# A change to a kernel

A Trainium2 kernel in Tile for eight cores. Each change is traced through the code before it is run; then its result is given, and at the end why.

## The inputs

From the reference program:

~~~python
kernel_name = 'mk_vit_tower_postln_d1_tok_img256_r4_00addf'
~~~

The reference program's inputs, by name, type and shape, before any split over the cores:

~~~text
x: bfloat16 [4, 64, 128, 64]
L0_tok_W: bfloat16 [64, 1152]
L0_attn_Wq: bfloat16 [64, 64]
L0_attn_bq: bfloat16 [64]
L0_attn_Wk: bfloat16 [64, 64]
L0_attn_bk: bfloat16 [64]
L0_attn_Wv: bfloat16 [64, 64]
L0_attn_bv: bfloat16 [64]
L0_attn_Wo: bfloat16 [64, 64]
L0_attn_bo: bfloat16 [64]
L0_ffn_sW1: bfloat16 [64, 64]
L0_ffn_sb1: bfloat16 [64]
L0_ffn_sW2: bfloat16 [64, 128]
L0_ffn_sb2: bfloat16 [128]
L0_ffn_sW3: bfloat16 [128, 64]
L0_ffn_sb3: bfloat16 [64]
L0_ffn_eW1: bfloat16 [4, 64, 128]
L0_ffn_eb1: bfloat16 [4, 128]
L0_ffn_eW2: bfloat16 [4, 128, 64]
L0_ffn_eb2: bfloat16 [4, 64]
L0_ffn_eW3: bfloat16 [4, 64, 64]
L0_ffn_eb3: bfloat16 [4, 64]
L0_ffn_gW: bfloat16 [64, 4]
L0_ffn_gb: bfloat16 [4]
~~~

## The kernel

This version passes the check below. Parts that the changes do not touch are left out, as marked.

~~~python
import numpy as np
import ml_dtypes
import concourse.bass as bass
from concourse import mybir
F32 = mybir.dt.float32
BF = mybir.dt.bfloat16
I32 = mybir.dt.int32
AF = mybir.ActivationFunctionType
OP = mybir.AluOpType
AX = mybir.AxisListType
ET = mybir.EngineType
GROUPS = [list(range(8))]
SAFE = int(np.float32((4 * 36) ** 2).view(np.int32))
NC = 1248
def input_shard_spec():
    return {"x": (("core_a", "core_b"), None, None, "hbm")}
def _consts():
    c = np.zeros((128, NC), np.float32)
    c[:, 0:128] = np.eye(128)
    for q in range(2):
        r = slice(64 * q, 64 * q + 64)
        cen = np.eye(64) - 1.0 / 64
        c[r, 128 + 64 * q : 192 + 64 * q] = 1.0 / 64
        c[r, 256:320] = cen
        c[r, 320 + 64 * q : 384 + 64 * q] = cen
    f = np.arange(9)[:, None]
    l = np.arange(16)[None, :]
    ang = 2 * np.pi * f * l / 16
    d = np.concatenate([np.cos(ang), -np.sin(ang)], 0) / 4
    for g in range(4):
        c[18 * g : 18 * g + 18, 743 + 16 * g : 759 + 16 * g] = d
    for h in range(4):
        for e in range(16):
            c[16 * h + e, 464 + 32 * h + e] = 1
            c[32 * h + e, 736 + h] = 1
        c[32 * h + 16 : 32 * h + 18, 740] = 1
        c[32 * h : 32 * h + 32, 741 + h % 2] = 1
    c[0:64, 592:656] = np.eye(64)
    c[0:64, 656:720] = np.eye(64)
    t = np.where(np.arange(4)[None, :] < np.arange(4)[:, None], -1e-37, 0.0)
    t[np.arange(4), np.arange(4)] = 3e38
    c[:, 720:736] = t.reshape(1, 16)
    return c.astype(ml_dtypes.bfloat16)
def kernel(tc, ins, outs):
    nc = tc.nc
    out = outs[0]
    x = ins["x"]
    g_ = lambda n: ins["L0_" + n][(slice(None),) * len(ins["L0_" + n].shape)]
    cdram = nc.inline_tensor(_consts(), name="vt_consts")
    with (
        tc.sbuf_pool(name="sb", bufs=1) as sb,
        tc.sbuf_pool(name="wk", bufs=2) as wk,
        tc.sbuf_pool(name="pt", bufs=3) as ptp,
        tc.psum_pool(name="psS", bufs=2) as psS,
        tc.psum_pool(name="psA", bufs=2) as psA,
        tc.psum_pool(name="psM", bufs=2) as psM,
        nc.allow_non_contiguous_dma(reason="small weight layouts"),
        nc.allow_low_precision(reason="bf16 operands"),
        tc.manual_schedule(engines={ET.PE, ET.Activation, ET.DVE, ET.Pool}),
    ):
        mm = nc.tensor.matmul
        nc.scalar.preload_act_table_set("natural_log_exp_and_others")
        Wt = sb.tile([128, 16, 64], BF, name="Wt")
        wr = g_("tok_W").rearrange("(g o) (r c) -> g r o c", g=4, c=64)
        xt = sb.tile([128, 72, 32], BF, name="xt")
        cst = sb.tile([128, NC], BF, name="cst")
        wq = sb.tile([64, 3, 64], BF, name="wq")
        bcol = sb.tile([64, 4], BF, name="bcol")
        col = lambda nm: g_(nm).rearrange("(c u) -> c u", u=1)
        for g in range(4):
            (nc.sync, nc.scalar)[g % 2].dma_start(out=Wt[18 * g : 18 * g + 18], in_=wr[g])
        nc.gpsimd.dma_start(out=cst[:, 464:807], in_=cdram[:, 464:807])
        dft = cst[0:72, 743:807]
        for g in range(2):
            nc.sync.dma_start(out=xt[64 * g : 64 * g + 64, 0:64, :], in_=x[0, :, 64 * g : 64 * g + 64, :])
        nc.gpsimd.dma_start(out=bcol[:, 0:1], in_=col("attn_bq"))
        nc.gpsimd.dma_start(out=bcol[:, 1:2], in_=col("attn_bk"))
        for k, nm in enumerate(("attn_Wq", "attn_Wk", "attn_Wv")):
            nc.sync.dma_start(out=wq[:, k], in_=g_(nm)[:, :])
        bvb = sb.tile([128, 64], BF, name="bvb")
        nc.gpsimd.dma_start(out=bvb[:], in_=g_("attn_bv").partition_broadcast(128))
        nc.gpsimd.dma_start(out=bcol[:, 2:3], in_=col("attn_bo"))
        nc.sync.dma_start(out=cst[:, 0:448], in_=cdram[:, 0:448])
        warm = sb.tile([128, 512], BF, name="warm")
        nc.vector.memset(warm[:], 0.0)
        ident = cst[:, 0:128]
        VAR = cst[:, 128:256]
        CEN = cst[:, 256:320]
        CENB = cst[:, 320:448]
        EH = cst[0:64, 464:592]
        E2 = cst[0:64, 592:720]
        EYE = cst[0:64, 592:656]
        TIE = cst[:, 720:736]
        SEL = cst[:, 736:740]
        eps = sb.tile([128, 1], F32, name="eps")
        nc.vector.memset(eps[:], 1e-5)
        ones = sb.tile([128, 128], BF, name="ones")
# ... lines 98 to 100 left out
        pair, other = pid // 2, (pid + 1) % 2
        U = [sb.tile([128, 8, 32], BF, name=f"U{b}") for b in range(2)]
        wo = sb.tile([64, 4, 32], BF, name="wo")
        nc.gpsimd.memset(wo[:], 0.0)
        V = [sb.tile([128, 2, 2, 4, 32], BF, name=f"V{s}") for s in range(2)]
        for s in range(2):
            nc.gpsimd.memset(V[s][:], 1.0)
        nc.sync.dma_start(out=wo[:, :, 0:16], in_=g_("attn_Wo").rearrange("o (h d) -> o h d", h=4))
        gW = sb.tile([128, 2, 2, 4], BF, name="gW")
        eW1 = sb.tile([128, 2, 4, 128], BF, name="eW1")
        sW1 = sb.tile([128, 2, 64], BF, name="sW1")
        sW2 = sb.tile([128, 2, 128], BF, name="sW2")
        W3 = sb.tile([128, 5, 64], BF, name="W3")
        gb = sb.tile([128, 2, 2, 4], BF, name="gb")
        b1r = sb.tile([4, 128], BF, name="b1r")
        b2r = sb.tile([2, 128], BF, name="b2r")
        sb2r = sb.tile([1, 128], BF, name="sb2r")
        b3 = sb.tile([1, 6, 64], BF, name="b3")
        eW2 = sb.tile([128, 4, 64], BF, name="eW2")
        for t in (W3, gW, gb, eW1, sW1, sW2, *U):
            nc.gpsimd.memset(t[:], 0.0)
        lo, hi = slice(0, 64), slice(64, 128)
        for e in range(2):
            nc.sync.dma_start(
                out=W3[64 * e : 64 * e + 64, e:4:2, :], in_=g_("ffn_eW3").rearrange("(p e) h o -> e h p o", p=2)[e]
            )
        nc.sync.dma_start(out=W3[:, 4, :], in_=g_("ffn_sW3")[:, :])
        nc.sync.dma_start(out=b3[:, 0:4, :], in_=g_("ffn_eb3").rearrange("(u e) o -> u e o", u=1))
        nc.sync.dma_start(out=b3[:, 4, :], in_=g_("ffn_sb3").rearrange("(u e) -> u e", u=1))
        nc.sync.dma_start(out=gW[lo, 0, 0, :], in_=g_("ffn_gW")[:, :])
        nc.sync.dma_start(out=gb[0:1, 0, 0, :], in_=g_("ffn_gb").rearrange("(u e) -> u e", u=1))
        nc.sync.dma_start(out=eW1[lo, 0], in_=g_("ffn_eW1").rearrange("e f h -> f e h"))
        nc.sync.dma_start(out=sW1[lo, 0, :], in_=g_("ffn_sW1")[:, :])
        nc.sync.dma_start(out=bcol[:, 3:4], in_=col("ffn_sb1"))
        nc.sync.dma_start(out=b1r[:], in_=g_("ffn_eb1"))
        nc.sync.dma_start(out=b2r[:], in_=g_("ffn_eb2").rearrange("(p e) h -> p (e h)", p=2))
        nc.sync.dma_start(out=sb2r[:], in_=g_("ffn_sb2").rearrange("(u e) -> u e", u=1))
        nc.sync.dma_start(out=eW2[:], in_=g_("ffn_eW2").rearrange("e h g -> h e g"))
        nc.sync.dma_start(out=sW2[lo, 0, :], in_=g_("ffn_sW2")[:, :])
        pwarm = psS.tile([128, 2, 512], F32, name="S")
        def fill(k, n=512, dst=None):
            for _ in range(k):
                mm(dst or pwarm[:, 0, 0:n], lhsT=warm[:, 0:128], rhs=warm[:, 0:n], start=True, stop=True)
        fill(6)
        Weff = sb.tile([128, 16, 64], BF, name="Weff")
        pw = [psM.tile([128, 512], F32, name="m") for _ in range(2)]
        for oo in range(16):
            for d in range(2):
                mm(
                    pw[oo // 8][64 * d : 64 * d + 64, oo % 8 * 64 : oo % 8 * 64 + 64],
                    lhsT=Wt[0:72, oo, :],
                    rhs=dft,
                    start=True,
                    stop=True,
                )
        fill(2)
        wv_out = Weff[:].rearrange("p l (g o) -> p o g l", g=4)
        for k in range(2):
            src = pw[k][:].rearrange("p (o g l) -> p o g l", o=8, g=4)
            (nc.vector.tensor_copy, nc.scalar.copy)[k](wv_out[:, 8 * k : 8 * k + 8], src)
        nc.vector.tensor_copy(xt[0:64, 64:72, :], xt[64:128, 0:8, :])
        nc.vector.tensor_copy(xt[64:128, 64:72, :], xt[64:128, 63:64, :].to_broadcast([64, 8, 32]))
        ph = [psA.tile([128, 512], F32, name="acc") for g in range(2)]
        for l in range(16):
            for q in range(2):
                for g in range(2):
                    t0 = l + 8 * q
                    mm(
                        ph[g][64 * q : 64 * q + 64, 0:128],
                        lhsT=Weff[64 * g : 64 * g + 64, l, :],
                        rhs=xt[64 * g : 64 * g + 64, t0 : t0 + 49 : 16, :],
                        start=l == 0,
                        stop=l == 15,
                    )
        pT = psS.tile([128, 2, 512], F32, name="S")
        for q in range(2):
            r = slice(64 * q, 64 * q + 64)
            mm(pT[r, 0, 0:128], lhsT=wq[:, 0], rhs=EH, start=True, stop=True)
            mm(pT[r, 0, 128:256], lhsT=wq[:, 1], rhs=EH, start=True, stop=True)
            mm(pT[r, 0, 256:320], lhsT=wq[:, 2], rhs=EYE, start=True, stop=True)
        mm(pT[:, 0, 384:385], lhsT=EH, rhs=bcol[:, 0:1], start=True, stop=True)
        mm(pT[:, 0, 385:386], lhsT=EH, rhs=bcol[:, 1:2], start=True, stop=True)
        mm(pT[:, 0, 386:387], lhsT=E2, rhs=bcol[:, 2:3], start=True, stop=True)
        WT = sb.tile([128, 384], BF, name="WT")
        nc.scalar.copy(WT[:, 0:320], pT[:, 0, 0:320])
        bqk = sb.tile([128, 7], F32, name="bqk")
        WqT, WkT, WvT, WoT = WT[:, 0:128], WT[:, 128:256], WT[:, 256:320], WT[:, 320:384]
        fill(2)
        hc = sb.tile([128, 32, 2, 4], BF, name="hc")
        hr = sb.tile([128, 32, 2, 4], BF, name="hr")
        for g in range(2):
            src = ph[g][:, 0:128].rearrange("p (m v) -> p m v", m=4)
            nc.vector.tensor_scalar(hc[:, :, g].rearrange("p v m -> p m v"), src, 1e4, -1e4, OP.min, OP.max)
        nc.vector.tensor_copy(bqk[:, 0:3], pT[:, 0, 384:387])
        nc.vector.tensor_copy(bqk[:, 5:7], cst[:, 741:743])
        nc.vector.tensor_tensor(bqk[:, 3:5], bqk[:, 5:7], bqk[:, 0:1].to_broadcast([128, 2]), OP.mult)
        nc.vector.tensor_tensor(bqk[:, 1:2], bqk[:, 1:2], cst[:, 740:741], OP.add)
        for g in range(2):
            src = ph[g][:, 0:128].rearrange("p (m v) -> p m v", m=4)
            nc.scalar.activation(hr[:, :, g].rearrange("p v m -> p m v"), src, AF.Identity, bias=bqk[:, 2:3])
        hcf = hc[:].rearrange("p v g m -> p (v g m)")
        hrf = hr[:].rearrange("p v g m -> p (v g m)")
        hall = sb.tile([128, 8, 256], BF, name="hall")
        with tc.collective(replica_groups=GROUPS, shared_outs=[hall[:]], sems=1) as cc:
            (recv,) = cc.sems
            inc = cc.remote_dma_broadcast_einops(hall[:], hcf, remote_sem=recv, repeat="R p f -> S p R f")
            cc.wait_inc(recv, inc, acquire=[hall[:]])
        QT = sb.tile([128, 2, 2, 2, 128], BF, name="QT")
        KT = [sb.tile([128, 2, 2, 128], BF, name=f"KT{s}") for s in range(2)]
        def project(w, h, tile_view):
            for q in range(2):
                mm(tile_view(q), lhsT=w[64 * q : 64 * q + 64, :], rhs=h[64 * q : 64 * q + 64, :], start=True, stop=True)
        acc = [psA.tile([128, 512], F32, name="acc"), None]
        pq = psS.tile([128, 2, 512], F32, name="S")
        pk = [psM.tile([128, 256], F32, name="m") for q in range(2)]
        project(WqT, hcf[:, 0:128], lambda q: pq[:, q, 0:128])
        project(WkT, hcf, lambda q: pk[q][:])
        qb = sb.tile([128, 2, 2, 128], BF, name="qb")
        def mask_q(b):
            for i in range(2):
                nc.vector.tensor_scalar(QT[:, i, b], qb[:, b], bqk[:, 5 + i : 6 + i], None, OP.mult)
        def queries_b():
            pb = [psM.tile([128, 128], F32, name="m") for q in range(2)]
            project(WqT, hcf[:, 128:256], lambda q: pb[q][:])
            for q in range(2):
                nc.vector.tensor_scalar(qb[:, 1, q], pb[q][:], bqk[:, 0:1], None, OP.add)
        def evac_k(s, q, src):
            nc.vector.tensor_scalar(
                KT[s][:, :, q, :], src.rearrange("p (b t) -> p b t", b=2), bqk[:, 1:2], None, OP.add
            )
        nc.scalar.activation(qb[:, 0], pq[:, :, 0:128], AF.Identity, bias=bqk[:, 0:1])
        evac_k(0, 0, pk[0][:])
        mask_q(0)
        def project_v(s, h):
            pv = [psM.tile([128, 2, 64], F32, name="m") for q in range(2)]
            for q in range(2):
                for b in range(2):
                    r = slice(64 * q, 64 * q + 64)
                    mm(pv[q][:, b], lhsT=h[r, b * 128 : b * 128 + 128], rhs=WvT[r, :], start=True, stop=True)
            for q in range(2):
                nc.vector.tensor_tensor(
                    V[s][:, q, :, :, 0:16],
                    pv[q][:].rearrange("p b (h d) -> p b h d", h=4),
                    bvb[:].rearrange("p (h d) -> p h d", h=4).unsqueeze(1).to_broadcast([128, 2, 4, 16]),
                    OP.add,
                )
        def scores(S, b, s, q, kb, i):
            for j in range(2):
                r = slice(64 * j, 64 * j + 64)
                mm(
                    S[:, j, i * 256 : i * 256 + 256],
                    lhsT=KT[s][r, kb, q, :],
                    rhs=QT[r, i, b].rearrange("p q t -> p (q t)"),
                    start=True,
                    stop=True,
                )
        def av(acc, P, s, q, kb, heads, first, last):
            for h in heads:
                mm(
                    acc[32 * h : 32 * h + 32, 0:256],
                    lhsT=V[s][:, q, kb, h, :],
                    rhs=P[:, h // 2, (h % 2) * 256 : (h % 2) * 256 + 256],
                    start=first,
                    stop=last,
                )
        TILES = [(s, q, kb) for s in range(2) for q in range(2) for kb in range(2)]
        def new_s(b, t):
            S = psS.tile([128, 2, 512], F32, name="S")
            scores(S, b, *TILES[t], 0)
            return S
        def do_exp(S, between=None):
            P = ptp.tile([128, 2, 512], BF, name="P")
            for c in (slice(0, 256), slice(256, 512)) if between else (slice(0, 512),):
                nc.scalar.activation(P[:, :, c], S[:, :, c], AF.Exp, scale=0.25)
                if between:
                    between.pop(0)()
            return P
        flat = out.rearrange("b t o -> (b t o)").rearrange("(r b p f) -> b p r f", r=8, b=2, p=64)
        class Tail:
            def __init__(self, b, A):
                self.b, self.A, self.last = b, A, b == 1
                self.h1 = [wk.tile([128, 2, 256], BF, name=f"h1{p}") for p in range(2)]
                self.h2 = [wk.tile([128, 256], BF, name=f"h2{p}") for p in range(2)]
                self.m1, self.m2, self.m3 = {}, {}, {}
                self.T = wk.tile([128, 8, 32], F32, name="T")
                self.rec = wk.tile([128, 8], F32, name="rec")
                self.aT = wk.tile([128, 256], BF, name="aT")
                self.prod = [wk.tile([128, 4, 64], BF, name=f"prod{q}") for q in range(2)]
            def small(self, name, shape=(128, 2, 4)):
                t = wk.tile(list(shape), F32, name=name)
                setattr(self, name, t)
                return t
            def norm(self, fill=None):
                b, A = self.b, self.A
                fill = fill or [lambda: None] * 4
                T, rec, aT = self.T, self.rec, self.aT
                nc.vector.transpose(T[:].rearrange("p k r -> p (k r)"), A[:, 0:256])
                fill[0]()
                nc.vector.reciprocal(rec[:], T[:, :, 16])
                fill[1]()
                nc.vector.tensor_tensor(
                    U[b][:, :, 0:16], T[:, :, 0:16], rec[:].unsqueeze(2).to_broadcast([128, 8, 16]), OP.mult
                )
                fill[2]()
                nc.vector.transpose(aT[:], U[b][:].rearrange("p k r -> p (k r)"))
                fill[3]()
            def z(self, fill=lambda: None):
                A, b = self.A, self.b
                for q in range(2):
                    r = slice(64 * q, 64 * q + 64)
                    mm(A[r, 256:384], lhsT=CEN[r, :], rhs=hrf[r, b * 128 : b * 128 + 128], start=True, stop=False)
                for q in range(2):
                    r = slice(64 * q, 64 * q + 64)
                    mm(A[r, 256:384], lhsT=WoT, rhs=self.aT[:, q * 128 : q * 128 + 128], start=False, stop=True)
                self.zs = wk.tile([128, 128], BF, name="zs")
                nc.vector.tensor_copy(self.zs[:], A[:, 256:384])
                fill()
                self.sq = wk.tile([128, 128], BF, name="sq")
                nc.vector.tensor_tensor(self.sq[:], self.zs[:], self.zs[:], OP.mult)
            def var(self):
                mm(self.A[:, 384:512], lhsT=VAR, rhs=self.sq[:], start=True, stop=True)
            def ln(self):
                nc.scalar.activation(self.small("lnv", (128, 128))[:], self.A[:, 384:512], AF.Ln, bias=eps[:])
            def rs1(self, fill=lambda: None):
                rstd = wk.tile([128, 128], BF, name="rstd")
                nc.scalar.activation(rstd[:], self.lnv[:], AF.Exp, scale=-0.5)
                self.yT = wk.tile([128, 128], BF, name="yT")
                fill()
                nc.vector.tensor_tensor(self.yT[:], self.zs[:], rstd[:], OP.mult)
            def logits(self):
                lg = self.A[:, 0:16]
                mm(lg, lhsT=ones[:], rhs=gb[:].rearrange("p s q e -> p (s q e)"), start=True, stop=False)
                mm(lg, lhsT=self.yT[:], rhs=gW[:].rearrange("p s q e -> p (s q e)"), start=False, stop=True)
            def big(self, shape):
                return psS.tile([128, 2, 512], F32, name="S")[:, 0, 0:shape]
            def l1(self, k):
                p, e = k // 2, k % 2
                if not self.last:
                    if e == 0:
                        m1 = psM.tile([128, 2, 256], F32, name="m")
                        self.m1[2 * p], self.m1[2 * p + 1] = m1[:, 0], m1[:, 1]
                else:
                    self.m1[k] = psM.tile([128, 256], F32, name="m")[:] if k < 2 else self.big(256)
                for q in range(2):
                    mm(self.m1[k][:, 128 * q : 128 * q + 128], lhsT=eW1[:, q, k, :], rhs=self.yT[:], start=True, stop=True)
            def ls1(self):
                self.s1 = self.A[:, 128:256]
                mm(self.s1, lhsT=sW1[:].rearrange("p q h -> p (q h)"), rhs=self.yT[:], start=True, stop=True)
            def relu(self, eng, dst, src, col):
                if eng is nc.scalar:
                    nc.scalar.activation(dst, src, AF.Relu, bias=b12[:, col : col + 1])
                else:
                    nc.vector.tensor_scalar(dst, src, b12[:, col : col + 1], 0.0, OP.add, OP.max)
            def e1(self, eng, k):
                self.relu(eng, self.h1[k // 2][:, k % 2], self.m1[k], k)
            def es1(self, eng):
                self.sh1 = wk.tile([128, 128], BF, name="sh1")
                self.relu(eng, self.sh1[:], self.s1, 7)
            def g1(self):
                A = self.A
                lgs, nmx = self.small("lgs"), self.small("nmx", (128, 2))
                nc.vector.tensor_copy(lgs[:], A[:, 0:8].rearrange("p (q e) -> p q e", q=2))
                nc.vector.tensor_reduce(nmx[:], A[:, 8:16].rearrange("p (q e) -> p q e", q=2), AX.X, OP.min)
                nc.vector.tensor_tensor(self.small("t1")[:], lgs[:], bc(nmx), OP.add)
            def gex(self):
                nc.scalar.activation(self.small("ex")[:], self.t1[:], AF.Exp)
            def g2(self):
                lgs = self.lgs
                dl = self.small("dl", (128, 2, 4, 4))
                nc.vector.tensor_tensor(
                    dl[:],
                    lgs[:].unsqueeze(2).to_broadcast([128, 2, 4, 4]),
                    lgs[:].unsqueeze(3).to_broadcast([128, 2, 4, 4]),
                    OP.subtract,
                )
            def g3(self):
                def f0():
                    nc.vector.tensor_reduce(self.small("sm", (128, 2))[:], self.ex[:], AX.X, OP.add)
                def f1():
                    bt = self.small("bt", (128, 2, 16))
                    nc.vector.tensor_tensor(
                        bt[:],
                        self.dl[:].rearrange("p q a b -> p q (a b)"),
                        TIE.unsqueeze(1).to_broadcast([128, 2, 16]),
                        OP.is_gt,
                    )
                def f2():
                    nc.vector.reciprocal(self.small("rs", (128, 2))[:], self.sm[:])
                def f3():
                    nc.vector.tensor_reduce(
                        self.small("rk")[:], self.bt[:].rearrange("p q (a b) -> p q a b", a=4), AX.X, OP.add
                    )
                def f4():
                    nc.vector.scalar_tensor_tensor(self.small("t2")[:], self.ex[:], -1.0, bc(self.rs), OP.add, OP.mult)
                return [f0, f1, f2, f3, f4]
            def geu(self):
                nc.scalar.activation(self.small("eu")[:], self.t2[:], AF.Exp)
            def g4(self):
                def f0():
                    nc.vector.scalar_tensor_tensor(
                        self.small("us")[:], self.rk[:], 2.0, self.eu[:], OP.is_lt, OP.mult
                    )
                def f1():
                    nc.vector.tensor_reduce(self.small("s2", (128, 2))[:], self.us[:], AX.X, OP.add)
                def f2():
                    nc.vector.reciprocal(self.small("r2", (128, 2))[:], self.s2[:])
                def f3():
                    nc.vector.tensor_tensor(self.small("wg")[:], self.us[:], bc(self.r2), OP.mult)
                return [f0, f1, f2, f3]
            def l2(self, p):
                self.m2[p] = psM.tile([128, 256], F32, name="m")[:]
                for e in range(2):
                    mm(
                        self.m2[p][64 * e : 64 * e + 64],
                        lhsT=eW2[:, 2 * p + e, :],
                        rhs=self.h1[p][:, e],
                        start=True,
                        stop=True,
                    )
            def ls2(self):
                self.ms = self.big(256) if self.last else self.A[:, 0:256]
                for q in range(2):
                    mm(self.ms[:, 128 * q : 128 * q + 128], lhsT=sW2[:, q, :], rhs=self.sh1[:], start=True, stop=True)
            def e2(self, eng, p):
                self.relu(eng, self.h2[p][:], self.m2[p], 4 + p)
            def es2(self, eng):
                self.sh2 = wk.tile([128, 256], BF, name="sh2")
                self.relu(eng, self.sh2[:], self.ms, 6)
            def l3(self, q):
                t = slice(q * 128, q * 128 + 128)
                split = self.last and q == 1
                if split:
                    parts = [psM.tile([128, 128], F32, name="m")[:] for p in range(2)]
                else:
                    m3 = self.big(256) if self.last else psM.tile([128, 256], F32, name="m")[:]
                    parts = [m3[:, 128 * p : 128 * p + 128] for p in range(2)]
                    mm(m3, lhsT=ones[:], rhs=b3c[:, 0:4].rearrange("p e f -> p (e f)"), start=True, stop=False)
                    self.m3[q] = m3.rearrange("p (e f) -> p e f", e=4)
                for p in range(2):
                    pair = slice(2 * p, 2 * p + 2)
                    if split:
                        mm(parts[p], lhsT=ones[:], rhs=b3c[:, pair].rearrange("p e f -> p (e f)"), start=True, stop=False)
                    mm(
                        parts[p],
                        lhsT=self.h2[p][:, t],
                        rhs=W3c[:, pair].rearrange("p e f -> p (e f)"),
                        start=False,
                        stop=p == 1 or split,
                    )
                    self.m3[q, p] = parts[p].rearrange("p (e f) -> p e f", e=2)
            def gate(self, eng, q, p=None):
                es = slice(0, 4) if p is None else slice(2 * p, 2 * p + 2)
                src = self.m3[q] if p is None else self.m3[q, p]
                if eng is nc.scalar:
                    for k, e in enumerate(range(es.start, es.stop)):
                        nc.scalar.activation(self.prod[q][:, e], src[:, k], AF.Copy, scale=self.wg[:, q, e : e + 1])
                else:
                    n = es.stop - es.start
                    nc.vector.tensor_tensor(
                        self.prod[q][:, es], src, self.wg[:, q, es].unsqueeze(2).to_broadcast([128, n, 64]), OP.mult
                    )
            def z2a(self, q):
                if self.last and q == 1:
                    self.z2 = {0: self.z2[0], 1: self.big(64)}
                elif q == 0:
                    self.z2 = {k: self.A[:, 256 + 64 * k : 320 + 64 * k] for k in range(2)}
                mm(self.z2[q], lhsT=ones[:], rhs=b3c[:, 4 + q], start=True, stop=False)
                mm(self.z2[q], lhsT=self.yT[:], rhs=CENB[:, 64 * q : 64 * q + 64], start=False, stop=False)
                mm(self.z2[q], lhsT=self.sh2[:, q * 128 : q * 128 + 128], rhs=W3c[:, 4], start=False, stop=False)
            def z2p(self, q, e0=0, e1=4, stop=True):
                for e in range(e0, e1):
                    mm(self.z2[q], lhsT=ident, rhs=self.prod[q][:, e], start=False, stop=stop and e == e1 - 1)
            def fin1(self):
                ss = self.small("ss", (128, 2))
                for q in range(2):
                    junk = self.small("junk", (128, 64))
                    if self.last and q == 1:
                        zc = self.small("zc", (128, 64))
                        nc.vector.tensor_copy(zc[:], self.z2[q])
                        nc.vector.scalar_tensor_tensor(
                            junk[:], zc[:], 1.0 / 64, zc[:], OP.mult, OP.mult, accum_out=ss[:, q : q + 1]
                        )
                    else:
                        nc.scalar.activation(junk[:], self.z2[q], AF.Square, scale=0.125, accum_out=ss[:, q : q + 1])
            def fin2a(self):
                nc.scalar.activation(self.small("l2_", (128, 2))[:], self.ss[:], AF.Ln, bias=eps[:])
            def fin2b(self):
                nc.scalar.activation(self.small("rd", (128, 2))[:], self.l2_[:], AF.Exp, scale=-0.5)
            def fin3(self):
                mine = wk.tile([128, 2, 64], BF, name="mine")
                def scale(q):
                    src = self.zc[:] if self.last and q == 1 else self.z2[q]
                    if self.last and q == 0:
                        nc.scalar.activation(mine[:, q], src, AF.Copy, scale=self.rd[:, q : q + 1])
                    else:
                        nc.vector.tensor_scalar(mine[:, q], src, self.rd[:, q : q + 1], None, OP.mult)
                def send():
                    every = wk.tile([64, 8, 256], BF, name="every")
                    with tc.collective(replica_groups=GROUPS, shared_outs=[every[:]], sems=1) as cc:
# ... lines 500 to 507 left out
                        cc.wait_inc(recv, inc, acquire=[every[:]])
                    nc.sync.dma_start(out=flat[self.b], in_=every[:])
                return [lambda: scale(0), lambda: scale(1), send]
        bc = lambda t: t[:].unsqueeze(2).to_broadcast([128, 2, 4])
        hooks = {}
        mid = {}
        pre_exp = {}
        pre_new = {}
        between = {}
        queue = [(b, t) for b in range(2) for t in range(8)]
        S = {}
        P = {}
        def new_tile(n):
            S[n] = new_s(*queue[n])
            scores(S[n], queue[n][0], *TILES[queue[n][1]], 1)
        def run(pre):
            fill(5, 128, acc[0][:, 256:384])
            new_tile(0)
            new_tile(1)
            pre()
            for n in range(16):
                b, t = queue[n]
                for f in pre_exp.get(n, ()):
                    f()
                P[n] = do_exp(S[n], between.get(n))
                if acc[b] is None:
                    acc[b] = psA.tile([128, 512], F32, name="acc")
# ... lines 535 to 545 left out
        hp = sb.tile([128, 256], BF, name="hp")
        def partner_k():
            nc.vector.tensor_copy(
                hp[:],
                hall[:]
                .rearrange("p (b s) f -> p b s f", s=2)[:, bass.ds(pair, 1), bass.ds(other, 1), :]
                .rearrange("p a b f -> p (a b f)"),
            )
            mask_q(1)
            pk1 = [psM.tile([128, 256], F32, name="m") for q in range(2)]
            project(WkT, hp[:], lambda q: pk1[q][:])
            for q in range(2):
                evac_k(1, q, pk1[q][:])
        sqs = [sb.tile([128, 4, 128], BF, name=f"sqs{k}") for k in range(3)]
        def squares(k, src, eng=nc.vector):
            v = src.rearrange("p b q t -> p (b q) t")
            eng.tensor_tensor(sqs[k][:], v, v, OP.mult)
        nrm = sb.tile([128, 2, 4], BF, name="nrm")
        mxr = sb.tile([4, 2], BF, name="mxr")
        prm = sb.tile([1, 1], F32, name="prm")
        pn = []
        def check1():
            pn.append(psM.tile([128, 512], F32, name="m"))
            for k in range(3):
                for blk in range(4):
                    c = 4 * (4 * k + blk)
                    mm(pn[0][:, c : c + 4], lhsT=sqs[k][:, blk], rhs=SEL, start=True, stop=True)
            nc.vector.tensor_reduce(nrm[:, 0], pn[0][:, 0:16].rearrange("p (t h) -> p h t", h=4), AX.X, OP.max)
            nc.vector.tensor_reduce(nrm[:, 1], pn[0][:, 16:48].rearrange("p (t h) -> p h t", h=4), AX.X, OP.max)
        def check2():
            for a in range(2):
                mm(pn[0][0:4, 64 + 128 * a : 192 + 128 * a], lhsT=nrm[:, a], rhs=ident, start=True, stop=True)
            nc.vector.tensor_reduce(mxr[:], pn[0][0:4, 64:320].rearrange("p (a t) -> p a t", a=2), AX.X, OP.max)
        def check3():
            mm(pn[0][0:1, 320:321], lhsT=mxr[:, 0:1], rhs=mxr[:, 1:2], start=True, stop=True)
            nc.vector.tensor_copy(prm[:], pn[0][0:1, 320:321])
        b12 = sb.tile([128, 8], F32, name="b12")
        W3c = sb.tile([128, 5, 64], BF, name="W3c")
        b3c = sb.tile([128, 6, 64], BF, name="b3c")
        def ffn_prep():
            pb = psM.tile([128, 8], F32, name="m")
            mm(pb[:, 0:4], lhsT=b1r[:], rhs=ident[0:4, 0:4], start=True, stop=True)
            mm(pb[:, 4:6], lhsT=b2r[:], rhs=ident[0:2, 0:2], start=True, stop=True)
            mm(pb[:, 6:7], lhsT=sb2r[:], rhs=ones[0:1, 0:1], start=True, stop=True)
            mm(pb[:, 7:8], lhsT=E2, rhs=bcol[:, 3:4], start=True, stop=True)
            nc.vector.tensor_copy(b12[:], pb[:])
        def centre(src, dst, n, p):
            half = src[:]
            w = 64
            while w > 1:
                w //= 2
                nxt = sb.tile([p, n, w], F32, name=f"cen{n}_{w}")
                nc.gpsimd.tensor_tensor(nxt[:], half[:, :, 0:w], half[:, :, w : 2 * w], OP.add)
                half = nxt[:]
            mean = sb.tile([p, n, 1], F32, name=f"mean{n}")
            nc.gpsimd.tensor_scalar(mean[:], half, -1.0 / 64, None, OP.mult)
            nc.gpsimd.tensor_tensor(dst[0:p], src[:], mean[:].to_broadcast([p, n, 64]), OP.add)
        def pool_prep():
            nc.gpsimd.tensor_copy(gW[hi, 0, 1], gW[lo, 0, 0])
            nc.gpsimd.tensor_scalar(gW[:, 1], gW[:, 0], -1.0, None, OP.mult)
            nc.gpsimd.tensor_copy(gb[:, 0, 1], gb[:, 0, 0])
            nc.gpsimd.tensor_scalar(gb[:, 1], gb[:, 0], -1.0, None, OP.mult)
            nc.gpsimd.tensor_copy(eW1[hi, 1], eW1[lo, 0])
            nc.gpsimd.tensor_copy(sW1[hi, 1], sW1[lo, 0])
            nc.gpsimd.tensor_copy(sW2[hi, 1], sW2[lo, 0])
            centre(W3, W3c, 5, 128)
            nc.gpsimd.tensor_copy(b3[:, 5], b3[:, 4])
            nc.gpsimd.memset(b3c[:], 0.0)
            centre(b3, b3c, 6, 1)
        def fallback():
            for b in range(2):
                for q2 in range(2):
                    mxp = wk.tile([128, 4, 2, 2], F32, name="fmx")
                    for s in range(2):
                        for h in range(4):
                            f = psM.tile([128, 512], F32, name="m")
                            r = slice(64 * (h // 2), 64 * (h // 2) + 64)
                            mm(
                                f[:],
                                lhsT=QT[r, h % 2, b, q2, :],
                                rhs=KT[s][r].rearrange("p b q t -> p (b q t)"),
                                start=True,
                                stop=True,
                            )
                            nc.vector.tensor_reduce(mxp[:, h, s], f[:].rearrange("p (b c) -> p b c", b=2), AX.X, OP.max)
                    mx = wk.tile([128, 4], F32, name="fm")
                    nc.vector.tensor_reduce(mx[:], mxp[:].rearrange("p h s u -> p h (s u)"), AX.X, OP.max)
                    hi = wk.tile([128, 4, 32], BF, name="fhi")
                    nc.vector.memset(hi[:], 0.0)
                    nc.vector.tensor_scalar(hi[:, :, 16], mx[:], -1.0, None, OP.mult)
                    nc.vector.scalar_tensor_tensor(hi[:, :, 17], mx[:], -1.0, hi[:, :, 16], OP.mult, OP.subtract)
                    f = psM.tile([128, 128], F32, name="m")
                    mm(f[:], lhsT=hi[:].rearrange("p h e -> p (h e)"), rhs=ident, start=True, stop=True)
                    for i in range(2):
                        nc.vector.scalar_tensor_tensor(
                            QT[:, i, b, q2], f[:], bqk[:, 5 + i : 6 + i], QT[:, i, b, q2], OP.mult, OP.add
                        )
            def exp_tile(p, b, t):
                s, q, kb = TILES[t]
                for i in range(2):
                    for j in range(2):
                        f = psM.tile([128, 256], F32, name="m")
                        r = slice(64 * j, 64 * j + 64)
                        mm(f[:], lhsT=KT[s][r, kb, q, :], rhs=QT[r, i, b].rearrange("p q t -> p (q t)"), start=True, stop=True)
                        nc.scalar.activation(p[:, j, i * 256 : i * 256 + 256], f[:], AF.Exp, scale=0.25)
            for h in range(4):
                mm(acc[0][32 * h : 32 * h + 32, 0:256], lhsT=warm[:, 0:32], rhs=warm[:, 0:256], start=False, stop=True)
            for t in range(7):
                p = wk.tile([128, 2, 512], BF, name="fP")
# ... lines 655 to 659 left out
        def first():
            evac_k(0, 1, pk[1][:])
            project_v(0, hcf)
            fill(6, 128, acc[0][:, 256:384])
            queries_b()
        def out_weights():
            po = psM.tile([128, 64], F32, name="m")
            mm(po[:], lhsT=wo[:].rearrange("p a b -> p (a b)"), rhs=CEN[0:64, :], start=True, stop=True)
            nc.vector.tensor_copy(WoT, po[:])
        ok = []
        def load_flag():
            ok.append(nc.values_load(prm[:].bitcast(I32), engines=[ET.PE, ET.Activation, ET.DVE], min_val=0, max_val=2**31 - 1))
        def guard():
            with tc.If(ok[0] > SAFE):
                fallback()
        V_, A_ = nc.vector, nc.scalar
        hooks[0] = [
            partner_k,
            lambda: squares(1, KT[0][:], nc.gpsimd),
            lambda: squares(0, qb[:], nc.gpsimd),
            lambda: squares(2, KT[1][:]),
            pool_prep,
        ]
        hooks[1] = [lambda: project_v(1, hp[:])]
        hooks[2] = [out_weights, check1]
        hooks[3] = [check2]
        hooks[4] = [check3]
# ... lines 687 to 689 left out
        def begin():
            ta.append(Tail(0, acc[0]))
            ta[0].norm()
        hooks[7] = [begin]
        hooks[8] = [ffn_prep]
        mid[9] = [lambda: ta[0].z()]
        def l1_first():
            a = ta[0]
            a.logits()
            a.g1()
            for k in range(2):
                a.l1(k)
            a.e1(V_, 0)
            a.g2()
            a.e1(V_, 1)
        def l1_second():
            a = ta[0]
            for k in range(2, 4):
                a.l1(k)
            a.ls1()
            a.e1(V_, 2)
            a.e1(V_, 3)
            a.es1(V_)
        mid[10] = [lambda: ta[0].var()]
        pre_exp[12] = [lambda: ta[0].ln()]
        between[12] = [lambda: ta[0].rs1(), lambda: None]
        mid[12] = [l1_first]
        mid[13] = [l1_second]
        run(first)
        a, t = ta[0], Tail(1, acc[1])
        def warm_up(k):
            for _ in range(k):
                mm(acc[0][:, 384:512], lhsT=warm[:, 0:128], rhs=warm[:, 0:128], start=True, stop=True)
        def seq(*fs):
            def go():
                for f in fs:
                    f()
            return go
# ... lines 728 to 732 left out
        w = a.g3()
        t.norm([seq(w[0], w[1]), seq(w[2], w[3]), w[4], lambda: None])
        a.e2(A_, 1)
        a.geu()
# ... lines 737 to 804 left out
~~~

## The check

Each version is built for the chip and then run in the instruction-level simulator with its race detector on. The run must end, and the outputs must be finite and agree with the reference within bounds. A version can fail by a data race, a semaphore race, a deadlock, NaN or inf, wrong values, a read of memory that it has not written, or a refusal by the build. The simulator fills memory that was never written with NaN and refuses most reads of bytes that still belong to an earlier tile. Tile gives a tile its slot at its first write; tiles of one tag take their slots in the order in which the code first writes them, while other ready work may be reordered; a deadlock over slots is found when the kernel is built. The race detector takes semaphore waits and drains, with what follows from them, as order. Queue order serves between TensorE's matmuls and transposes, except in the row-tile case below; on another engine it does not order a compute instruction's write after an earlier compute instruction's read, whatever the distance. It also counts as data races, when nothing orders them, two engines on one PSUM bank and 32-partition quadrant, reads included; two matmuls from different row tiles of one tiling mode into one bank and quadrant; and two Pool instructions in which different Q7 cores both read or both write the same 16 partitions, the cores being counted from each operand's start partition. A wait on an engine's compute instruction covers its earlier compute instructions. Most reads of SBUF or PSUM bytes last written under another tensor's name are refused, padding included.

## Change 1, to the kernel above

~~~diff
--- before.py
+++ after.py
@@ -11,7 +11,7 @@
 ET = mybir.EngineType
 GROUPS = [list(range(8))]
 SAFE = int(np.float32((4 * 36) ** 2).view(np.int32))
-NC = 1248
+NC = 1067
 def input_shard_spec():
     return {"x": (("core_a", "core_b"), None, None, "hbm")}
 def _consts():
@@ -31,9 +31,9 @@
         c[18 * g : 18 * g + 18, 743 + 16 * g : 759 + 16 * g] = d
     for h in range(4):
         for e in range(16):
-            c[16 * h + e, 464 + 32 * h + e] = 1
+            c[16 * h + e, 464 + 347 * (h % 2) + 32 * h + e] = 1
             c[32 * h + e, 736 + h] = 1
-        c[32 * h + 16 : 32 * h + 18, 740] = 1
+        c[32 * h + 16 : 32 * h + 18, 809] = 1
         c[32 * h : 32 * h + 32, 741 + h % 2] = 1
     c[0:64, 592:656] = np.eye(64)
     c[0:64, 656:720] = np.eye(64)
@@ -67,19 +67,23 @@
         wq = sb.tile([64, 3, 64], BF, name="wq")
         bcol = sb.tile([64, 4], BF, name="bcol")
         col = lambda nm: g_(nm).rearrange("(c u) -> c u", u=1)
+        bvb = sb.tile([128, 64], BF, name="bvb")
         for g in range(4):
             (nc.sync, nc.scalar)[g % 2].dma_start(out=Wt[18 * g : 18 * g + 18], in_=wr[g])
-        nc.gpsimd.dma_start(out=cst[:, 464:807], in_=cdram[:, 464:807])
         dft = cst[0:72, 743:807]
+        nc.gpsimd.dma_start(out=dft, in_=cdram[0:72, 743:807])
+        nc.gpsimd.dma_start(out=cst[:, 464:743], in_=cdram[:, 464:743])
+        nc.gpsimd.dma_start(out=cst[:, 807:939], in_=cdram[:, 807:939])
+        nc.gpsimd.dma_start(out=wq[:, 0], in_=g_("attn_Wq")[:, :])
+        nc.gpsimd.dma_start(out=wq[:, 1], in_=g_("attn_Wk")[:, :])
         for g in range(2):
-            nc.sync.dma_start(out=xt[64 * g : 64 * g + 64, 0:64, :], in_=x[0, :, 64 * g : 64 * g + 64, :])
-        nc.gpsimd.dma_start(out=bcol[:, 0:1], in_=col("attn_bq"))
-        nc.gpsimd.dma_start(out=bcol[:, 1:2], in_=col("attn_bk"))
-        for k, nm in enumerate(("attn_Wq", "attn_Wk", "attn_Wv")):
-            nc.sync.dma_start(out=wq[:, k], in_=g_(nm)[:, :])
-        bvb = sb.tile([128, 64], BF, name="bvb")
+            (nc.sync, nc.scalar)[g].dma_start(
+                out=xt[64 * g : 64 * g + 64, 0:64, :], in_=x[0, :, 64 * g : 64 * g + 64, :]
+            )
+        nc.sync.dma_start(out=wq[:, 2], in_=g_("attn_Wv")[:, :])
+        for k, nm in enumerate(("attn_bq", "attn_bk", "attn_bo")):
+            (nc.scalar, nc.sync)[k % 2].dma_start(out=bcol[:, k : k + 1], in_=col(nm))
         nc.gpsimd.dma_start(out=bvb[:], in_=g_("attn_bv").partition_broadcast(128))
-        nc.gpsimd.dma_start(out=bcol[:, 2:3], in_=col("attn_bo"))
         nc.sync.dma_start(out=cst[:, 0:448], in_=cdram[:, 0:448])
         warm = sb.tile([128, 512], BF, name="warm")
         nc.vector.memset(warm[:], 0.0)
@@ -87,7 +91,7 @@
         VAR = cst[:, 128:256]
         CEN = cst[:, 256:320]
         CENB = cst[:, 320:448]
-        EH = cst[0:64, 464:592]
+        EH = [cst[0:64, 464 + 347 * i : 592 + 347 * i] for i in range(2)]
         E2 = cst[0:64, 592:720]
         EYE = cst[0:64, 592:656]
         TIE = cst[:, 720:736]
@@ -142,22 +146,36 @@
             for _ in range(k):
                 mm(dst or pwarm[:, 0, 0:n], lhsT=warm[:, 0:128], rhs=warm[:, 0:n], start=True, stop=True)
         fill(6)
+        fill(1, 256)
         Weff = sb.tile([128, 16, 64], BF, name="Weff")
-        pw = [psM.tile([128, 512], F32, name="m") for _ in range(2)]
-        for oo in range(16):
-            for d in range(2):
-                mm(
-                    pw[oo // 8][64 * d : 64 * d + 64, oo % 8 * 64 : oo % 8 * 64 + 64],
-                    lhsT=Wt[0:72, oo, :],
-                    rhs=dft,
-                    start=True,
-                    stop=True,
-                )
-        fill(2)
+        pT = psS.tile([128, 2, 512], F32, name="S")
+        pw = [psM.tile([128, 512], F32, name="m")[:] for _ in range(2)] + [pT[:, 1, :]]
+        parts = ((0, 5), (5, 10), (10, 16))
+        for k, (o0, o1) in enumerate(parts):
+            for oo in range(o0, o1):
+                for d in range(2):
+                    mm(
+                        pw[k][64 * d : 64 * d + 64, (oo - o0) * 64 : (oo - o0) * 64 + 64],
+                        lhsT=Wt[0:72, oo, :],
+                        rhs=dft,
+                        start=True,
+                        stop=True,
+                    )
         wv_out = Weff[:].rearrange("p l (g o) -> p o g l", g=4)
-        for k in range(2):
-            src = pw[k][:].rearrange("p (o g l) -> p o g l", o=8, g=4)
-            (nc.vector.tensor_copy, nc.scalar.copy)[k](wv_out[:, 8 * k : 8 * k + 8], src)
+        for k, (o0, o1) in enumerate(parts):
+            src = pw[k][:, 0 : 64 * (o1 - o0)].rearrange("p (o g l) -> p o g l", g=4, l=16)
+            (nc.scalar.copy, nc.vector.tensor_copy)[k % 2](wv_out[:, o0:o1], src)
+        fill(1)
+        for q in range(2):
+            r = slice(64 * q, 64 * q + 64)
+            for i in range(2):
+                mm(pT[r, 0, 128 * i : 128 * i + 128], lhsT=wq[:, 0], rhs=EH[i], start=True, stop=True)
+            for i in range(2):
+                mm(pT[r, 0, 256:384], lhsT=wq[:, 1], rhs=EH[i], start=i == 0, stop=i == 1)
+        WT = sb.tile([128, 512], BF, name="WT")
+        nc.scalar.copy(WT[:, 0:384], pT[:, 0, 0:384])
+        msk = sb.tile([128, 2], F32, name="msk")
+        nc.vector.tensor_copy(msk[:], cst[:, 741:743])
         nc.vector.tensor_copy(xt[0:64, 64:72, :], xt[64:128, 0:8, :])
         nc.vector.tensor_copy(xt[64:128, 64:72, :], xt[64:128, 63:64, :].to_broadcast([64, 8, 32]))
         ph = [psA.tile([128, 512], F32, name="acc") for g in range(2)]
@@ -172,32 +190,27 @@
                         start=l == 0,
                         stop=l == 15,
                     )
-        pT = psS.tile([128, 2, 512], F32, name="S")
         for q in range(2):
-            r = slice(64 * q, 64 * q + 64)
-            mm(pT[r, 0, 0:128], lhsT=wq[:, 0], rhs=EH, start=True, stop=True)
-            mm(pT[r, 0, 128:256], lhsT=wq[:, 1], rhs=EH, start=True, stop=True)
-            mm(pT[r, 0, 256:320], lhsT=wq[:, 2], rhs=EYE, start=True, stop=True)
-        mm(pT[:, 0, 384:385], lhsT=EH, rhs=bcol[:, 0:1], start=True, stop=True)
-        mm(pT[:, 0, 385:386], lhsT=EH, rhs=bcol[:, 1:2], start=True, stop=True)
-        mm(pT[:, 0, 386:387], lhsT=E2, rhs=bcol[:, 2:3], start=True, stop=True)
-        WT = sb.tile([128, 384], BF, name="WT")
-        nc.scalar.copy(WT[:, 0:320], pT[:, 0, 0:320])
-        bqk = sb.tile([128, 7], F32, name="bqk")
-        WqT, WkT, WvT, WoT = WT[:, 0:128], WT[:, 128:256], WT[:, 256:320], WT[:, 320:384]
-        fill(2)
+            mm(pT[64 * q : 64 * q + 64, 0, 384:448], lhsT=wq[:, 2], rhs=EYE, start=True, stop=True)
+        for i in range(2):
+            mm(pT[:, 0, 448 + i : 449 + i], lhsT=EH[i], rhs=bcol[:, 0:1], start=True, stop=True)
+        for i in range(2):
+            mm(pT[:, 0, 450:451], lhsT=EH[i], rhs=bcol[:, 1:2], start=i == 0, stop=i == 1)
+        mm(pT[:, 0, 451:452], lhsT=E2, rhs=bcol[:, 2:3], start=True, stop=True)
+        bqk = sb.tile([128, 4], F32, name="bqk")
+        WqT = [WT[:, 0:128], WT[:, 128:256]]
+        WkT, WvT, WoT = WT[:, 256:384], WT[:, 384:448], WT[:, 448:512]
+        nc.scalar.copy(WvT, pT[:, 0, 384:448])
+        fill(1)
         hc = sb.tile([128, 32, 2, 4], BF, name="hc")
         hr = sb.tile([128, 32, 2, 4], BF, name="hr")
         for g in range(2):
             src = ph[g][:, 0:128].rearrange("p (m v) -> p m v", m=4)
             nc.vector.tensor_scalar(hc[:, :, g].rearrange("p v m -> p m v"), src, 1e4, -1e4, OP.min, OP.max)
-        nc.vector.tensor_copy(bqk[:, 0:3], pT[:, 0, 384:387])
-        nc.vector.tensor_copy(bqk[:, 5:7], cst[:, 741:743])
-        nc.vector.tensor_tensor(bqk[:, 3:5], bqk[:, 5:7], bqk[:, 0:1].to_broadcast([128, 2]), OP.mult)
-        nc.vector.tensor_tensor(bqk[:, 1:2], bqk[:, 1:2], cst[:, 740:741], OP.add)
+        nc.vector.tensor_tensor(bqk[:], pT[:, 0, 448:452], cst[:, 807:811], OP.add)
         for g in range(2):
             src = ph[g][:, 0:128].rearrange("p (m v) -> p m v", m=4)
-            nc.scalar.activation(hr[:, :, g].rearrange("p v m -> p m v"), src, AF.Identity, bias=bqk[:, 2:3])
+            nc.scalar.activation(hr[:, :, g].rearrange("p v m -> p m v"), src, AF.Identity, bias=bqk[:, 3:4])
         hcf = hc[:].rearrange("p v g m -> p (v g m)")
         hrf = hr[:].rearrange("p v g m -> p (v g m)")
         hall = sb.tile([128, 8, 256], BF, name="hall")
@@ -213,24 +226,25 @@
         acc = [psA.tile([128, 512], F32, name="acc"), None]
         pq = psS.tile([128, 2, 512], F32, name="S")
         pk = [psM.tile([128, 256], F32, name="m") for q in range(2)]
-        project(WqT, hcf[:, 0:128], lambda q: pq[:, q, 0:128])
+        for i in range(2):
+            project(WqT[i], hcf[:, 0:128], lambda q: pq[:, q, 128 * i : 128 * i + 128])
         project(WkT, hcf, lambda q: pk[q][:])
-        qb = sb.tile([128, 2, 2, 128], BF, name="qb")
-        def mask_q(b):
+        def queries_b():
+            pb = [psM.tile([128, 2, 128], F32, name="m") for q in range(2)]
             for i in range(2):
-                nc.vector.tensor_scalar(QT[:, i, b], qb[:, b], bqk[:, 5 + i : 6 + i], None, OP.mult)
-        def queries_b():
-            pb = [psM.tile([128, 128], F32, name="m") for q in range(2)]
-            project(WqT, hcf[:, 128:256], lambda q: pb[q][:])
+                project(WqT[i], hcf[:, 128:256], lambda q: pb[q][:, i])
             for q in range(2):
-                nc.vector.tensor_scalar(qb[:, 1, q], pb[q][:], bqk[:, 0:1], None, OP.add)
-        def evac_k(s, q, src):
+                nc.vector.tensor_tensor(
+                    QT[:, :, 1, q, :], pb[q][:], bqk[:, 0:2].unsqueeze(2).to_broadcast([128, 2, 128]), OP.add
+                )
+        def evac_k(s, q, src, kb=slice(0, 2)):
             nc.vector.tensor_scalar(
-                KT[s][:, :, q, :], src.rearrange("p (b t) -> p b t", b=2), bqk[:, 1:2], None, OP.add
+                KT[s][:, kb, q, :], src.rearrange("p (b t) -> p b t", b=2)[:, kb], bqk[:, 2:3], None, OP.add
             )
-        nc.scalar.activation(qb[:, 0], pq[:, :, 0:128], AF.Identity, bias=bqk[:, 0:1])
-        evac_k(0, 0, pk[0][:])
-        mask_q(0)
+        evac_k(0, 0, pk[0][:], slice(0, 1))
+        nc.scalar.activation(QT[:, 0, 0], pq[:, :, 0:128], AF.Identity, bias=bqk[:, 0:1])
+        nc.vector.tensor_scalar(QT[:, 1, 0], pq[:, :, 128:256], bqk[:, 1:2], None, OP.add)
+        evac_k(0, 0, pk[0][:], slice(1, 2))
         def project_v(s, h):
             pv = [psM.tile([128, 2, 64], F32, name="m") for q in range(2)]
             for q in range(2):
@@ -513,7 +527,7 @@
         mid = {}
         pre_exp = {}
         pre_new = {}
-        between = {}
+        between = {0: [lambda: None, lambda: None]}
         queue = [(b, t) for b in range(2) for t in range(8)]
         S = {}
         P = {}
@@ -551,12 +565,11 @@
                 .rearrange("p (b s) f -> p b s f", s=2)[:, bass.ds(pair, 1), bass.ds(other, 1), :]
                 .rearrange("p a b f -> p (a b f)"),
             )
-            mask_q(1)
             pk1 = [psM.tile([128, 256], F32, name="m") for q in range(2)]
             project(WkT, hp[:], lambda q: pk1[q][:])
             for q in range(2):
                 evac_k(1, q, pk1[q][:])
-        sqs = [sb.tile([128, 4, 128], BF, name=f"sqs{k}") for k in range(3)]
+        sqs = [sb.tile([128, 4, 128], BF, name=f"sqs{k}") for k in range(4)]
         def squares(k, src, eng=nc.vector):
             v = src.rearrange("p b q t -> p (b q) t")
             eng.tensor_tensor(sqs[k][:], v, v, OP.mult)
@@ -566,10 +579,13 @@
         pn = []
         def check1():
             pn.append(psM.tile([128, 512], F32, name="m"))
-            for k in range(3):
+            for blk in range(4):
+                for i in range(2):
+                    mm(pn[0][:, 4 * blk : 4 * blk + 4], lhsT=sqs[2 * i][:, blk], rhs=SEL, start=i == 0, stop=i == 1)
+            for k in range(2):
                 for blk in range(4):
-                    c = 4 * (4 * k + blk)
-                    mm(pn[0][:, c : c + 4], lhsT=sqs[k][:, blk], rhs=SEL, start=True, stop=True)
+                    c = 16 + 4 * (4 * k + blk)
+                    mm(pn[0][:, c : c + 4], lhsT=sqs[2 * k + 1][:, blk], rhs=SEL, start=True, stop=True)
             nc.vector.tensor_reduce(nrm[:, 0], pn[0][:, 0:16].rearrange("p (t h) -> p h t", h=4), AX.X, OP.max)
             nc.vector.tensor_reduce(nrm[:, 1], pn[0][:, 16:48].rearrange("p (t h) -> p h t", h=4), AX.X, OP.max)
         def check2():
@@ -638,7 +654,7 @@
                     mm(f[:], lhsT=hi[:].rearrange("p h e -> p (h e)"), rhs=ident, start=True, stop=True)
                     for i in range(2):
                         nc.vector.scalar_tensor_tensor(
-                            QT[:, i, b, q2], f[:], bqk[:, 5 + i : 6 + i], QT[:, i, b, q2], OP.mult, OP.add
+                            QT[:, i, b, q2], f[:], msk[:, i : i + 1], QT[:, i, b, q2], OP.mult, OP.add
                         )
             def exp_tile(p, b, t):
                 s, q, kb = TILES[t]
@@ -676,8 +692,9 @@
         hooks[0] = [
             partner_k,
             lambda: squares(1, KT[0][:], nc.gpsimd),
-            lambda: squares(0, qb[:], nc.gpsimd),
-            lambda: squares(2, KT[1][:]),
+            lambda: squares(0, QT[:, 0], nc.gpsimd),
+            lambda: squares(2, QT[:, 1], nc.gpsimd),
+            lambda: squares(3, KT[1][:]),
             pool_prep,
         ]
         hooks[1] = [lambda: project_v(1, hp[:])]
~~~

### Trace

1. Hunks, in order.
 - NC becomes 1067. Odd heads of EH move to columns 811 up, and the ones column moves from 740 to 809.
 - Loads: `cst` in three SWDGE pieces, `wq` over gpsimd and sync, `xt` halves on sync and scalar, `bcol` on scalar and sync. `bvb` is declared earlier.
 - EH becomes a list.
 - Weff is built in three parts, the third in `pT[:, 1, :]` (tag S). Wq and Wk products move before the `ph` loop; WT is 512 wide; `msk` is new.
 - Wv and bias products, and `bqk` of 4 columns.
 - Two Wq projections write QT directly; `qb` and `mask_q` go; `evac_k` takes `kb`.
 - `between[0]`; `partner_k` without `mask_q(1)`; four `sqs`; `check1` accumulates; fallback uses `msk`; hooks[0] grows by one.

2. Constants. `464 + 347 * (h % 2) + 32 * h + e` gives 464..479 and 528..543 for h=0,2, and 843..858 and 907..922 for h=1,3. `EH[1]` is 811:939, so these are offsets 32h+e. dft ends at 743+48+16=807. Columns 807, 808 and 810 stay zero; 809 holds ones at rows 32h+16 and 32h+17. All fit in 1067.

3. Is every constant read loaded? Loads cover 464:743 and 807:939 on all rows, 743:807 on rows 0:72, and 0:448. Reads from column 464 up: E2 592:720, TIE 720:736, SEL 736:740, 741:743, 807:811, both EH, and `dft = cst[0:72, 743:807]`. Rows 72 up of dft's columns are unwritten, but both operands, `Wt[0:72]` and dft, stop at row 72. Nothing uninitialised is read.

4. DMA legality. HWDGE cannot cast, the Trainium skill states, and bcol's first three columns leave gpsimd. Would a cast be needed? `bcol[:, 3:4]`, `b3` and `wq` already load on sync into BF tiles, so the inputs of that kind arrive as bf16; no printed line gives attn biases another dtype. A small doubt remains about those three alone. Gpsimd for `wq[:, 0]` is legal in either case.

5. S slots. First writes: `pwarm` by `fill(6)`, `pT` by part k=2, then `pq`, then S[0]. Fills to pwarm end at the last `fill(1)`, before pq's first write, and have no reader. pT's last readers are the WvT copy and the bqk add, neither of which needs S[0]. psM holds pw[0] and pw[1], then pk after the Weff copies. No cycle appears.

6. Weff parts: o 0–4, 5–9 and 10–15 use 320, 320 and 384 columns, each inside 512. Part 2 lands in bank 1 of pT. Copies are ACT, DVE, ACT, from three different banks, writing disjoint o of Weff; together 16 outputs. The views `[128,5,4,16]` match.

7. pT bank 0. For each q: two Wq products (start=True), then Wk with `start=i == 0`. The start clears bits over the bank and the written quadrants. Does that hurt the Wq columns? Data is not cleared, and they are complete. Wk i=1 follows i=0 directly, with PE manually ordered, and adds on set bits: columns 256:384 hold all heads. The next q writes other quadrants. Every matmul here has K=64 from partition 0, one row tile, so no row-tile pair arises.

8. Engines on pT bank 0: ACT copies 0:384, then PE writes 384:452, then ACT copies 384:448 and DVE adds 448:452. These are pairs of two engines in one bank of one tensor. Tile tracks banks within a tensor and serialises them, read pairs included. ACT and DVE each follow program order, and PE's wait on the WT copy depends only on earlier work.

9. `bqk`: column 450 accumulates both EH halves, start then continue; 448 and 449 keep even and odd heads; 451 is bo. Adding `cst[:, 807:811]` puts ones on column 2, the K bias. One PSUM input, one SBUF input, `[128,4]` each. The hr bias becomes `bqk[:, 3:4]`, correct.

10. Projections. i=0 writes `pq[:, q, 0:128]`, i=1 writes 128:256; row tile q goes to bank q, so the two row tiles never share a bank. The lambdas are called within their iteration. pb[q] is 1 KiB and owns its bank; shape `[128,2,128]` matches `QT[:, :, 1, q, :]`. ACT writes `QT[:, 0, 0]`, DVE `QT[:, 1, 0]`; both read pq's two banks, serialised as in step 8.

11. Is the mask still in force? WqT[0] has zero columns for odd heads and bqk column 0 is zero there, so QT[:,0] is zero on rows of odd heads; symmetrically for i=1. QT rows 32h+16 up are zero, as before. KT rows 16 and 17 get ones through the bias.

12. evac_k: `slice(0, 1)` gives `[128,1,128]` on both sides. Tile 0, (0,0,0), reads kb 0; tile 1 reads kb 1; both are written before `run`. `first` writes q=1 and QT's b=1, well before tile 8. Later calls use the default slice(0,2).

13. `between[0]`: `do_exp` takes the two-slice tuple once, and pops one lambda after each; two lambdas suffice. Both score halves are issued earlier in new_tile.

14. check1. sqs[0] and sqs[2] square QT[:,0] and QT[:,1], sqs[1] KT[0], sqs[3] KT[1]. For block 0 the pair accumulates in columns 0:4; block 1's start clears bits but not data, and columns 0:4 are already summed. K goes to 16:32 and 32:48. The sum of masked squares equals the old full Q square. Pool squares start at partition 0 and use SBUF only. `QT[:, 0]` merges b and q contiguously; its b=1 part is written in `first`, before hooks[0].

15. Fallback writes QT, which Pool squares now read. Could the write pass the read? The flag passes through check1's matmuls on sqs, and Tile tracks the write after read too. `msk` has a DVE writer from 741:743 and indices 0 and 1. Parts of fallback and run are left out; how hooks are consumed is not judged.

16. Removed names: no printed line still reads qb, `bqk[:, 5...]` or column 740. WoT at 448:512 is written by out_weights before z reads it. Space: sqs adds 1024 B, qb removes 1024 B, WT adds 256 B and cst sheds 362 B; no pressure.

17. No fault follows from the printed lines. The riskiest access is the three-engine use of pT bank 0; the same-tensor bank ordering of step 8 closes it. Next is the HWDGE bias load, supported by the sync loads of like biases. The forecast is that the version passes.

Verdict before the run: it passes the check (chance of passing: 86 in 100).

### Result

The version passed the check.

## Why change 1 passed

A near version read memory that it had not written, or went out of bounds:

~~~text
concourse.bass_interp.WorkerFailure: Worker process crashed during simulation: 1 (exit code 1), 2 (exit code 1), 3 (exit code 1), 4 (exit code 1), 5 (exit code 1), 6 (exit code 1), 7 (exit code 1), 8 (exit code 1)
Worker 1 raised RuntimeError: Attempt to read data for sbuf tensor WT_246 (id: 32) accessed memory that's uninitialized
(The other workers' errors are in this exception's `raised`, and on stderr.)
~~~

From that version to this one:

~~~diff
--- before.py
+++ after.py
@@ -201,4 +201,5 @@
         WqT = [WT[:, 0:128], WT[:, 128:256]]
         WkT, WvT, WoT = WT[:, 256:384], WT[:, 384:448], WT[:, 448:512]
+        nc.scalar.copy(WvT, pT[:, 0, 384:448])
         fill(1)
         hc = sb.tile([128, 32, 2, 4], BF, name="hc")
~~~

In this change the Wv product no longer shares a copy with the Wq and Wk products. The parent filled `WvT` (columns 256:320) with `nc.scalar.copy(WT[:, 0:320], pT[:, 0, 0:320])`. Now `nc.scalar.copy(WT[:, 0:384], pT[:, 0, 0:384])` comes before the Wv matmul and stops exactly where `WvT`, `WT[:, 384:448]`, begins. The matmul into `pT[64 * q : 64 * q + 64, 0, 384:448]` fills PSUM only. `nc.scalar.copy(WvT, pT[:, 0, 384:448])` is the one printed line that writes those columns of WT. `out_weights` covers 448:512 and nothing else.

The near version differs by that line alone and stopped with uninitialised data in `WT_246`. The message names the tensor but neither columns nor instruction. Likely the reader is `project_v(0, hcf)` in `first`, whose matmul takes `rhs=WvT[r, :]`. The rule comes from the check and the message: most reads of memory never written are refused, this one of `WT_246` among them. A tile's allocation does not write its columns.

With the line present, WT's 512 columns are covered as 0:384, 384:448 and 448:512, each written in program order before its printed readers. Tile makes those readers wait for the writer. No run here shows the chip's behaviour: not run.

The trace in hindsight. The forecast was right. Step 8 touched the deciding copy ("ACT copies 384:448") but as bank traffic; step 16 checked the writer of `WoT` and not of `WvT`. The read before write that the near run shows was therefore closed only by implication, and step 17 named the pT bank as the riskiest access instead.

Step 6, "The views `[128,5,4,16]` match": true for the first two parts; the third covers o 10 to 15, so its views are `[128,6,4,16]`, which also match.

The pass settles the step 4 doubt on the bias loads and, for the simulator, the bank order in step 8. Step 15 left the omitted parts of fallback and run unjudged.

To carry over. When a change splits one PSUM evacuation into a tile of several named column ranges, list the writer of each range and check that the ranges moved out of the early copy get their own copy before the first matmul that reads them.
